# A change to a kernel

A Trainium2 kernel in raw Bass. Each change is traced through the code before it is run; then its result is given, and at the end why.

## The inputs

From the reference program:

~~~python
kernel_name = 'mk_flamingo_gated_d1_seqx_r4_4b00b1'
~~~

The reference program's inputs, by name, type and shape:

~~~text
x: float32 [8, 256, 512]
fside_S2_0: float32 [256]
ctx_2048: float32 [8, 256, 512]
g_xattn: float32 [1]
g_ffn: float32 [1]
L0_xattn_k: float32 [32, 512]
L0_ffn_router_w: float32 [512, 8]
L0_ffn_gate_w: float32 [8, 512, 1024]
L0_ffn_up_w: float32 [8, 512, 1024]
L0_ffn_down_w: float32 [8, 1024, 512]
~~~

## The kernel

This version passes the check below. Parts that the changes do not touch are left out, as marked.

~~~python
import concourse.bass as bass
from concourse import mybir
from contextlib import ExitStack
def flamingo_layer_kernel(
    nc: bass.Bass,
    x_rows: bass.AP,
    x_back: bass.AP,
    ctx_cols: bass.AP,
    ctx_back: bass.AP,
    skip: bass.AP,
    g_xattn: bass.AP,
    g_ffn: bass.AP,
    k: bass.AP,
    router_w: bass.AP,
    gate_w: bass.AP,
    up_w: bass.AP,
    down_w: bass.AP,
    out: bass.AP,
):
    f32 = mybir.dt.float32
    f32r = mybir.dt.float32r
    i32 = mybir.dt.int32
    bf16 = mybir.dt.bfloat16
    ALU = mybir.AluOpType
    ACT = mybir.ActivationFunctionType
    AX = mybir.AxisListType.X
    P = 128
    G, _, L = x_rows.shape
    H = k.shape[0]
    J = 8
    NB = P // (2 * J)
    LB = L // P
    COL = NB * J * J
    E, _, I = gate_w.shape
    IB = I // P
    TILES = G + E + 1
    G1 = G - 2
    SPARE = 2
    GS = G - 6
    SPACE = G1 + E + SPARE * E
    FILL = 3
    EPS = 1e-5
    ROWS = G * P
    NOBODY = 2 * ROWS
    KPAD = P + L
    ROW = L + 16
    CH = 4
    CW = LB * I // CH
    MW = CH * CW
    kparts = nc.dram_tensor("kparts", [H, 2, KPAD], f32)
    x2_dram = nc.dram_tensor("x2_dram", [G, P, L], f32)
    sorted_x = nc.dram_tensor("sorted_x", [FILL * (G - 2) * P, ROW], f32)
# ... lines 53 to 55 left out
    def put(name, shape, dt=f32, at=None):
        size = 4
        for n in shape[1:]:
            size *= n
        size = (size + 31) // 32 * 32
        if at is None:
            at = place
        t = nc.alloc_sbuf_tensor_at(name, shape, dt, offset=at[0])
        at[0] += size
        return t
# ... lines 66 to 96 left out
    raw_at = place[0]
    raw = put("raw", [P, CH, CW])
    gate_at = place[0]
    gate = put("gate", [P, 4 * MW], f32r)
# ... lines 101 to 135 left out
    kv_lo = [put(f"kv_lo{u}", [P, 2, LB * COL], f32r, pair_at[u]) for u in range(2)]
    assert pair_at[0][0] <= gate_at + slot and pair_at[1][0] <= up_at + slot
    xn_rows = put("xn_rows", [P, G * (L + 1) + ROW - L - 1], f32, [up_at + slot])
    xn_all = xn_rows[:, 0:G * (L + 1)].rearrange("p (g n) -> p g n", n=L + 1)
# ... lines 140 to 145 left out
    xn2T = put("xn2T", [P, LB, P], f32, half[1])
    assert half[0][0] <= down_at + slot and half[1][0] <= up_at
    assert up_at + slot + 4 * (G * (L + 1) + ROW - L - 1) <= down_at
    chosen = put("chosen", [P, GS, P], f32, [down_at])
# ... lines 150 to 199 left out
    with ctx:
        def sem(name):
            return ctx.enter_context(nc.semaphore(name))
        psum = [ctx.enter_context(nc.psum_tensor(f"bank{n}", [P, 512], f32)) for n in range(4)]
        pairs = [ctx.enter_context(nc.psum_tensor(f"pair{n}", [P, 1024], f32)) for n in range(2)]
# ... lines 205 to 230 left out
        s_x2st = [sem(f"s_x2st{n}") for n in range(2)]
        s_wraw = [sem(f"s_wraw{n}") for n in range(CH)]
        s_one = sem("s_one")
        s_xtr0 = sem("s_xtr0")
        s_xT0 = sem("s_xT0")
        s_xlo0 = sem("s_xlo0")
        s_wup = [sem(f"s_wup{n}") for n in range(CH)]
        s_whi = sem("s_whi")
        s_var1 = sem("s_var1")
        s_sd1 = sem("s_sd1")
# ... lines 241 to 256 left out
        s_add2 = sem("s_add2")
        s_att = sem("s_att")
        s_x2 = sem("s_x2")
        s_var2 = sem("s_var2")
# ... lines 261 to 280 left out
        def wait(eng, s, value):
            if isinstance(value, int) and value <= 0:
                return
            eng.wait_ge(s, value)
        def stages(eng, body):
            for g in range(4):
                body(g, g % 2, g // 2)
            with eng.Fori(2, G // 2 - 1) as pair:
                body(2 * pair, 0, pair)
                body(2 * pair + 1, 1, pair)
            body(G - 2, 0, G // 2 - 1)
            body(G - 1, 1, G // 2 - 1)
        def blk(g, size=1):
            if isinstance(g, int):
                return slice(g * size, (g + 1) * size)
            return bass.ds(g * size, size)
        def known(g, test):
            return test(g) if isinstance(g, int) else True
        s_ready = [sem(f"s_ready_{n}") for n in ("gate", "up", "down")]
        def weight_chunk(kind, e, c):
            if kind < 2:
                w = gate_w if kind == 0 else up_w
                return w[blk(e), c * P:(c + 1) * P, :].rearrange("o p n -> (o p) n")
            rows = down_w[blk(e), 2 * c * P:(2 * c + 2) * P, :]
            return rows.rearrange("o (k p) n -> p (o k) n", p=P)
        def raw_chunk(kind, c):
            return raw[:, c, :] if kind < 2 else raw[:, c, :].rearrange("p (k n) -> p k n", k=2)
        GATE, UP, DOWN = range(3)
        ROUTE_STEPS = (4, 20, 24, 28, 41)
        def step(dve, n, instruction):
            instruction.then_inc(s_route, 1)
            dve.wait_ge(s_route, n)
        def pick_experts(dve, part, a, b):
            n = 0 if part == 0 else ROUTE_STEPS[1]
            V = nc.vector
# ... lines 316 to 325 left out
        def count_first(pe):
            pe.wait_ge(s_kv, 2 * G)
            pe.wait_ge(s_hot, 1)
            nc.tensor.matmul(v_bank[:, 0:(G1 + 1) * E], upper_b[:, :],
                             hot[:, 0:G1 + 1, :].rearrange("p g e -> p (g e)"), start=True, stop=False)
            for g in range(G1):
                nc.tensor.matmul(v_bank[:, (g + 1) * E:(G1 + 1) * E], ones_b[:, :],
                                        hot[:, g, :].unsqueeze(1).broadcast_to([P, G1 - g, E]),
                                        start=False, stop=False)
            for g in range(GS):
                last = nc.tensor.matmul(taken_bank, ones_b[:, :], hot[:, g, :], start=False, stop=(g == GS - 1))
            last.then_inc(s_cnt, 1)
        def count_last(pe):
            pe.wait_ge(s_hot, 2)
            nc.tensor.matmul(psum[2][:, 0:3 * E], upper_b[:, :],
                             hot[:, G1:G + 1, :].rearrange("p g e -> p (g e)"), start=True, stop=False)
            for g in range(2):
                last = nc.tensor.matmul(psum[2][:, (g + 1) * E:3 * E], ones_b[:, :],
                                        hot[:, G1 + g, :].unsqueeze(1).broadcast_to([P, 2 - g, E]),
                                        start=False, stop=(g == 1))
            last.then_inc(s_cnt, 1)
        def places_first(dve):
            n = ROUTE_STEPS[0]
            V = nc.vector
# ... lines 350 to 372 left out
        def choose(dve, groups):
            for g in groups:
                nc.vector.tensor_scalar(chosen[:, g, :], count_up[:, :], pos_f[:, g:g + 1], None, ALU.is_equal)\
                    .then_inc(s_choice, 1)
        def places_last(dve):
            n = ROUTE_STEPS[2]
            V = nc.vector
# ... lines 380 to 390 left out
        def tile_table(dve):
            n = ROUTE_STEPS[3]
            V = nc.vector
# ... lines 394 to 418 left out
        def scatter(eng, groups):
            for g in groups:
                nc.gpsimd.indirect_dma_start(
                    out=sorted_x[:, :], out_offset=bass.IndirectOffsetOnAxis(ap=pos[:, g:g + 1], axis=0),
                    in_=xn_rows[:, g * (L + 1):g * (L + 1) + ROW], in_offset=None).then_inc(s_scat, 16)
        def load_matrix(eng, kind, e, before=None, q_before=0):
            for c in range(CH):
                if before is not None:
                    eng.wait_ge(s_ready[before], q_before * CH + (c + 1))
                eng.dma_start(raw_chunk(kind, c), weight_chunk(kind, e, c)).then_inc(s_wraw[c], 16)
        def slot_parts(kind, slot, c):
            if kind == 2:
                return down_hi[:, c * CW:(c + 1) * CW], down_lo[:, c * CW:(c + 1) * CW]
            w = gate if kind == 0 else up
            o = slot * 2 * MW + c * CW
            return w[:, o:o + CW], w[:, o + MW:o + MW + CW]
        def first_raw(kind, c):
            return raw[:, c, :] if kind == GATE else up_raw[c][:, :]
        def first_high_parts(act, kind, chunks):
            for c in chunks:
                act.wait_ge(s_wraw[c] if kind == GATE else s_wup[c], 16)
                nc.scalar.activation(slot_parts(kind, 0, c)[0], first_raw(kind, c), ACT.Copy).then_inc(s_whi, 1)
        def first_low_parts(dve, kind, chunks):
            for c in chunks:
                hi, lo = slot_parts(kind, 0, c)
                dve.wait_ge(s_whi, kind * CH + c + 1)
                nc.vector.tensor_tensor(lo, first_raw(kind, c), hi.bitcast(f32), ALU.subtract)\
                    .then_inc(s_ready[kind], 1)
        gate_bank = pairs[0]
        up_bank = pairs[1]
# ... lines 449 to 480 left out
        FIRST = 5
        def tiles(eng, body):
            eng.wait_ge(s_tab, 1)
            prior = eng.value_load(n_used[0:1, 0:1], min_val=G - 2, max_val=TILES - 2)
            last = eng.value_load(n_used[0:1, 1:2], min_val=G - 1, max_val=TILES - 1)
            body(0)
            with eng.Fori(1, TILES - 1) as t:
                with eng.If(t < last):
                    body(t)
            return last, prior
        def half_of(t, n):
            return t[:, n * (LB // 2):(n + 1) * (LB // 2), :].rearrange("p b t -> p (b t)")
        def flat(t):
            return t[:, :, :].rearrange("p b t -> p (b t)")
        with nc.Block() as block:
            @block.sync
            def _(eng):
                def rows(dram, g):
                    return dram[blk(g), :, :].rearrange("o p n -> (o p) n")
                def load_x(g, u, n):
                    wait(eng, s_xn, g - 1)
                    eng.dma_start(x_in[:, u, :], rows(x_back, g)).then_inc(s_x[u], 16)
                def load_cK(g, u):
                    wait(eng, s_kv, 2 * (g - 1))
                    eng.dma_start(cK[:, u, :], rows(ctx_back, g)).then_inc(s_cK[u], 16)
                def load_cT(g, u):
                    wait(eng, s_p, (g - 1) * 2 * LB)
                    wait(eng, s_skp, g - 1)
                    eng.dma_start(cT[:, u, :], rows(ctx_cols, g)).then_inc(s_c[u], 16)
                def load_t(g, u):
                    wait(eng, s_y, g * 2 * LB - 2 * LB)
                    back = bass.AP(kparts, 4 * g * KPAD + 1, [[1, P], [KPAD, 4], [1, L]])
                    eng.dma_start(strip[u][:, :, :].bitcast(f32), back).then_inc(s_t[u], 16)
                def load_t_first():
                    for hh, done in enumerate((s_tfirst, s_t[0])):
                        back = bass.AP(kparts, 2 * hh * KPAD + 1, [[1, P], [KPAD, 2], [1, L]])
                        eng.dma_start(strip[0][:, 2 * hh:2 * hh + 2, :].bitcast(f32), back).then_inc(done, 16)
                def store_x2(g, u):
                    eng.wait_ge(s_x2, g + 1)
                    eng.dma_start(rows(x2_dram, g), x_res[:, u, :]).then_inc(s_x2st[u], 16)
                def fill_rows(g):
                    eng.dma_start(sorted_x[blk(g - 1, FILL * P), :].rearrange("(k p) n -> p k n", p=P),
                                  fill[:, :].unsqueeze(1).broadcast_to([P, FILL, ROW])).then_inc(s_zfill, 16)
                def stage(g, u, n):
# ... lines 525 to 537 left out
                    if known(g, lambda g: 1 <= g < G - 1):
                        fill_rows(g)
                    if isinstance(g, int) and g == G - 1:
                        eng.wait_ge(s_khi, 2 * G)
                        eng.wait_ge(s_klo, 2 * G)
                        eng.wait_ge(s_skip, 2 * G)
                        load_matrix(eng, GATE, 0)
                        eng.wait_ge(s_y, (G - 1) * 2 * LB)
                        eng.wait_ge(s_att, G - 1)
                        eng.wait_ge(s_xn, G)
                        for c in range(CH):
                            eng.dma_start(up_raw[c][:, :], weight_chunk(UP, 0, c)).then_inc(s_wup[c], 16)
                eng.dma_start(k_raw[:, :], k).then_inc(s_kin, 16)
                load_x(0, 0, 0)
# ... lines 552 to 568 left out
                eng.wait_ge(s_pos, 2)
                load_matrix(eng, DOWN, 0, GATE, 0)
                load_matrix(eng, GATE, 1, DOWN, 0)
                load_matrix(eng, UP, 1, GATE, 1)
                def load_three(q, before, q_before):
                    load_matrix(eng, GATE, q + 2, before, q_before)
                    load_matrix(eng, UP, q + 2, GATE, q + 2)
                    load_matrix(eng, DOWN, q + 1, UP, q + 2)
                load_three(0, UP, 1)
                with eng.Fori(1, E - 2) as q:
                    load_three(q, DOWN, q)
                load_matrix(eng, DOWN, E - 1, DOWN, E - 2)
                for u in range(2):
                    eng.wait_ge(s_x2st[u], 16 * (G // 2))
            @block.gpsimd
            def _(eng):
# ... lines 585 to 612 left out
                def skip_first(g, u, hh):
                    h = 2 * g + hh
                    eng.wait_ge(s_kv, h + 1)
                    wait(eng, s_skw, g - 1)
                    v = vc[:, u, :].rearrange("p (a r) -> p a r", r=2 * J)[:, :, hh * J:(hh + 1) * J]
                    same = kv[:, hh, :].rearrange("p (a d) -> p a d", d=J * J)[:, :, ::J + 1]
                    s_g = skip_b[:, blk(g, 2 * J)][:, hh * J:(hh + 1) * J]
                    nc.gpsimd.tensor_tensor(v, same, s_g.unsqueeze(1).broadcast_to([P, LB * NB, J]), ALU.mult)\
                        .then_inc(s_skip, 1)
                def kv_low(g, u, hh):
                    h = 2 * g + hh
                    eng.wait_ge(s_khi, h + 1)
                    wait(eng, s_y, (h - 3) * LB)
                    nc.gpsimd.tensor_tensor(kv_lo[u][:, hh, :], kv[:, hh, :], kv_hi[u][:, hh, :].bitcast(f32),
                                            ALU.subtract).then_inc(s_klo, 1)
                def skip_last(g, u, n):
                    eng.wait_ge(s_skc, g + 1)
                    eng.wait_ge(s_c[u], 16 * (n + 1))
                    wait(eng, s_att, g - 1)
                    nc.gpsimd.tensor_tensor(
                        prod[u][:, J, :].rearrange("p (a h j) -> p a h j", h=2, j=J),
                        cT[:, u, :].rearrange("p (a h j) -> p a h j", h=2, j=J),
                        skip_w[:, u, :, :].unsqueeze(3).broadcast_to([P, LB * NB, 2, J]), ALU.mult)\
                        .then_inc(s_skp, 1)
                def add_pairs(g, u):
                    eng.wait_ge(s_p, (g + 1) * 2 * LB)
                    nc.gpsimd.tensor_tensor(prod[u][:, 0:J // 2, :], prod[u][:, 0:J // 2, :],
                                            prod[u][:, J // 2:J, :], ALU.add).then_inc(s_add, 1)
                def add_first_pairs(g, u):
                    eng.wait_ge(s_p, g * 2 * LB + LB)
                    terms = prod[u][:, 0:J, :].rearrange("p i (a r) -> p i a r", r=2 * J)[:, :, :, 0:J]
                    nc.gpsimd.tensor_tensor(terms[:, 0:J // 2], terms[:, 0:J // 2], terms[:, J // 2:J], ALU.add)\
                        .then_inc(s_add, 1)
                def before_conv(g, u):
                    for hh in range(2):
                        if isinstance(g, int) and g == 0 and hh == 0:
                            eng.wait_ge(s_small, 32)
                            eng.wait_ge(s_klo, 1)
                        skip_first(g, u, hh)
                        if not isinstance(g, int) or g > 0 or hh > 0:
                            kv_low(g, u, hh)
                        if isinstance(g, int) and g == 1 and hh == 0:
                            add_first_pairs(0, 0)
                def stage(g, u, n):
                    if known(g, lambda g: g >= 2):
                        add_pairs(g - 1, 1 - u)
                    if known(g, lambda g: g >= 1):
                        skip_last(g - 1, 1 - u, n - 1 + u)
                    if known(g, lambda g: g < G - 1):
                        before_conv(g + 1, 1 - u)
# ... lines 663 to 674 left out
                def after(place, *waits):
                    for s, value in waits:
                        wait(eng, s, value)
                    nc.gpsimd.tensor_tensor(mark_pool[:, place:place + 1], one, one, ALU.mult)
                def low_x(t):
                    eng.wait_ge(s_xT, t + 1)
                    if not isinstance(t, int):
                        nc.gpsimd.tensor_tensor(flat(xT_lo), xT_raw[:, :], flat(xT_hi).bitcast(f32),
                                                ALU.subtract).then_inc(s_xlo, 1)
                    wait(eng, s_held, t)
                    nc.gpsimd.tensor_tensor(id_next[:, :], xs[:, L:L + 1], one, ALU.mult).then_inc(s_next, 1)
                def out_rows(t):
                    eng.wait_ge(s_ys, t + 1)
                    eng.wait_ge(s_x2s, 16 * (t + 1))
                    nc.gpsimd.tensor_tensor(ys[:, :], ys[:, :], x2s[:, :], ALU.add).then_inc(s_yadd, 1)
                    after(1, (s_yadd, t + 1))
                    nc.gpsimd.indirect_dma_start(
                        out=out.rearrange("g p n -> (g p) n"),
                        out_offset=bass.IndirectOffsetOnAxis(ap=id_rows[:, 0:1], axis=0),
                        in_=ys[:, :], in_offset=None, bounds_check=ROWS - 1, oob_is_err=False).then_inc(s_out, 16)
                def tile(t):
                    eng.wait_ge(s_next, t + 1)
                    nc.gpsimd.tensor_tensor(id_held[:, :], id_next[:, :], one, ALU.mult).then_inc(s_held, 1)
                    if not isinstance(t, int):
                        eng.wait_ge(s_silu, t + 1)
                        eng.wait_ge(s_upc, t + 1)
# ... lines 701 to 721 left out
                last, prior = tiles(eng, tile)
                after(0, (s_next, last + 1), (s_ready[DOWN], E * CH))
                nc.gpsimd.tensor_copy(id_end[:, :], id_next[:, :]).then_inc(s_id_end, 1)
                nc.gpsimd.memset(x2s_end[:, :], 0.0).then_inc(s_id_end, 1)
# ... lines 726 to 739 left out
            def _(act):
                def root1(g):
                    act.wait_ge(s_var1, g + 1)
                    nc.scalar.activation(sd1[:, :], ve1[:, :], ACT.Sqrt).then_inc(s_sd1, 1)
                def norm(dst, src, rs, nb, done):
                    nc.scalar.activation(dst, src, ACT.Identity, bias=nb[:, 0:1], scale=rs[:, 0:1]).then_inc(done, 1)
                def norm1(g, u):
                    act.wait_ge(s_nb1, g + 1)
                    wait(act, s_vtr, g)
                    norm(xn[:, :], x_in[:, u, :], rs1, nb1, s_xn)
                def norm2(g, u):
                    act.wait_ge(s_nb2, g + 1)
                    wait(act, s_x2tr, g - 1)
                    wait(act, s_xnc, g - 1)
                    norm(xn2[:, u, :], x_res[:, u, :], rs2, nb2, s_xn2)
                def xn2_out(g, u):
                    act.wait_ge(s_xn2, g + 1)
                    nc.scalar.activation(xn_all[:, blk(g), 0:L].rearrange("p o n -> p (o n)"), xn2[:, u, :],
                                         ACT.Copy).then_inc(s_xnc, 1)
                def k_high():
                    act.wait_ge(s_kin, 16)
                    nc.scalar.activation(k_hi[:, :], k_raw[:, :], ACT.Copy).then_inc(s_khalf, 1)
                def kv_high(g, u, hh):
                    h = 2 * g + hh
                    act.wait_ge(s_kv, h + 1)
                    wait(act, s_y, (h - 3) * LB)
                    nc.scalar.activation(kv_hi[u][:, hh, :], kv[:, hh, :], ACT.Copy).then_inc(s_khi, 1)
                def logits_out(g):
                    act.wait_ge(s_log, g + 1)
                    if known(g, lambda g: g < G - 2):
                        act.wait_ge(s_skf, g + 3)
                    nc.scalar.activation(logits[:, blk(g), :].rearrange("p o e -> p (o e)"), log_bank, ACT.Copy)\
                        .then_inc(s_logc, 1)
                def skip_out(g, u):
                    act.wait_ge(s_skf, g + 1)
                    wait(act, s_skp, g - 1)
                    nc.scalar.activation(skip_w[:, u, :, :].rearrange("p a h -> p (a h)"), skip_bank, ACT.Copy)\
                        .then_inc(s_skc, 1)
                def root2(g):
                    act.wait_ge(s_var2, g + 1)
                    nc.scalar.activation(sd2[:, :], ve2[:, :], ACT.Sqrt).then_inc(s_sd2, 1)
                def xn2T_out(g):
                    act.wait_ge(s_x2tr, g + 1)
                    wait(act, s_log, g)
                    nc.scalar.activation(xn2T[:, :, :].rearrange("p b t -> p (b t)"), x2T_bank, ACT.Copy)\
                        .then_inc(s_xn2T, 1)
                def stage(g, u, n):
                    more = known(g, lambda g: g < G - 1)
                    before = known(g, lambda g: g >= 1)
                    if known(g, lambda g: g >= 2):
                        xn2T_out(g - 2)
                    if more:
                        kv_high(g + 1, 1 - u, 0)
                    if known(g, lambda g: g >= 2):
                        logits_out(g - 2)
                    skip_out(g, u)
                    if more:
                        kv_high(g + 1, 1 - u, 1)
                    if known(g, lambda g: g < G - 2):
                        root1(g + 2)
                        norm1(g + 2, u)
                    if isinstance(g, int) and g == G - 1:
                        act.wait_ge(s_y, (G - 1) * 2 * LB)
                        first_high_parts(act, GATE, range(2))
                    if before:
                        root2(g - 1)
                        norm2(g - 1, 1 - u)
                        xn2_out(g - 1, 1 - u)
                    if isinstance(g, int) and g == G - 1:
                        first_high_parts(act, GATE, range(2, CH))
                act.dma_start(skip_b[:, :], bass.AP(skip.tensor, 0, [[0, P], [1, G * 2 * J]])).then_inc(s_small, 16)
                k_high()
                act.dma_start(router[:, :, :], router_w.rearrange("(b p) e -> p b e", p=P)).then_inc(s_small, 16)
                act.dma_start(tanh_x[:, :], bass.AP(g_xattn.tensor, 0, [[0, P], [1, 1]])).then_inc(s_gates, 16)
                root1(0)
                norm1(0, 0)
                act.dma_start(tanh_f[:, :], bass.AP(g_ffn.tensor, 0, [[0, P], [1, 1]])).then_inc(s_gates, 16)
                root1(1)
                norm1(1, 1)
                for n, (outer, done) in enumerate(((s_kv0, s_khi0), (s_kv, s_khi))):
                    some = slice(n * LB * COL // 2, (n + 1) * LB * COL // 2)
                    act.wait_ge(outer, 1)
                    nc.scalar.activation(kv_hi[0][:, 0, some], kv[:, 0, some], ACT.Copy).then_inc(done, 1)
                kv_high(0, 0, 1)
                act.wait_ge(s_gates, 32)
                nc.scalar.activation(tanh_x[:, :], tanh_x[:, :], ACT.Tanh).then_inc(s_tanh, 1)
                nc.scalar.activation(tanh_f[:, :], tanh_f[:, :], ACT.Tanh).then_inc(s_tanh, 1)
                stages(act, stage)
                xn2T_out(G - 2)
                logits_out(G - 2)
                act.wait_ge(s_y, G * 2 * LB)
                first_high_parts(act, UP, range(CH))
                root2(G - 1)
                norm2(G - 1, 1)
                xn2T_out(G - 1)
                xn2_out(G - 1, 1)
                logits_out(G - 1)
                nc.scalar.activation(mark_act[:, :], ones[:, 0:1], ACT.Silu)
                for n, (turned, done) in enumerate(((s_xtr0, s_xT0), (s_xtr, s_xT))):
                    act.wait_ge(turned, 1)
                    nc.scalar.activation(half_of(xT_hi_first, n), picked[n][:, 0:L // 2], ACT.Copy)\
                        .then_inc(done, 1)
                def load(t):
                    if not isinstance(t, int) or t > 1:
                        act.wait_ge(s_next, t)
                    at = at_one[0:1, 0:1] if isinstance(t, int) and t == 1 else tile_at[0:1, blk(t)]
                    place = bass.ds(act.value_load(at, min_val=0,
                                                   max_val=(FILL * (G - 2) - 1) * P), P)
                    act.dma_start(xs[:, :], sorted_x[place, 0:L + 1]).then_inc(s_xs, 16)
                def x_parts(t):
                    act.wait_ge(s_xtr, t + 1)
                    nc.scalar.activation(flat(xT_hi), x_bank[:, :], ACT.Copy)
                    wait(act, s_xlo, t)
                    nc.scalar.activation(xT_raw[:, :], x_bank[:, :], ACT.Copy).then_inc(s_xT, 1)
                def out_tile(t):
                    act.wait_ge(s_down, t + 1)
                    wait(act, s_out, 16 * t)
                    nc.scalar.activation(ys[:, :], out_bank[:, :], ACT.Copy, scale=tanh_f[:, 0:1]).then_inc(s_ys, 1)
                def tile(t):
                    if not isinstance(t, int):
                        act.wait_ge(s_gate, t + 1)
                        nc.scalar.activation(hid[:, :], gate_bank[:, :], ACT.Silu).then_inc(s_silu, 1)
                    if isinstance(t, int):
                        act.wait_ge(s_xtr, 2)
                        nc.scalar.activation(flat(xT_hi), x_bank[:, :], ACT.Copy).then_inc(s_xT, 1)
                        act.wait_ge(s_hid, 1)
                        nc.scalar.activation(mark_act[:, :], ones[:, 0:1], ACT.Copy).then_inc(s_upc, 1)
                    else:
                        act.wait_ge(s_up, t + 1)
                        wait(act, s_hlo, t)
                        nc.scalar.activation(mid[:, :], up_bank[:, :], ACT.Copy).then_inc(s_upc, 1)
                        x_parts(t + 1)
                    if known(t, lambda t: t > 0):
                        out_tile(t - 1)
                    load(t + 2)
                    act.wait_ge(s_htr, t + 1)
                    act.wait_ge(s_hid, t + 1)
                    for n in range(2):
                        nc.scalar.activation(hT_hi[:, n * LB:(n + 1) * LB, :].rearrange("p b t -> p (b t)"),
                                             h_bank[n][:, :], ACT.Copy)
                    for n in range(2):
                        last = nc.scalar.activation(mid[:, n * 512:(n + 1) * 512], h_bank[n][:, :], ACT.Copy)
                    last.then_inc(s_hT, 1)
                act.wait_ge(s_gate, 1)
                nc.scalar.activation(hid[:, :], gate_bank[:, :], ACT.Silu).then_inc(s_silu, 1)
                act.wait_ge(s_scat, 16 * G)
                act.wait_ge(s_one, 1)
                load(1)
                act.dma_start(id_first[:, :], sorted_x[0:P, L:ROW]).then_inc(s_id_first, 16)
                last, prior = tiles(act, tile)
                act.wait_ge(s_gate, last + 1)
                nc.scalar.activation(hid[:, :], gate_bank[:, :], ACT.Silu).then_inc(s_silu, 1)
                act.wait_ge(s_htr, last + 1)
                for n in range(2):
                    nc.scalar.activation(hT_hi_end[:, n * LB:(n + 1) * LB, :].rearrange("p b t -> p (b t)"),
                                         h_bank[n][:, :], ACT.Copy).then_inc(s_hi_end, 1)
                act.wait_ge(s_xs, 16 * last + 16)
                out_tile(prior)
            @block.vector
            def _(dve):
                def norm_first(src, mv, ve, done, steps, g):
                    nc.vector.bn_stats(stats[:, :], src).then_inc(steps, 1)
                    dve.wait_ge(steps, 3 * g + 1)
                    nc.vector.tensor_copy(mark_dve[:, :], stats[:, 0:1])
                    nc.vector.bn_aggr(mv[:, :], stats[:, :]).then_inc(steps, 1)
                    dve.wait_ge(steps, 3 * g + 2)
                    nc.vector.tensor_scalar(ve[:, :], mv[:, 1:2], EPS, None, ALU.add).then_inc(done, 1)
                def norm_last(mv, sd, rs, nb, s_sd, s_norm, done, steps, g):
                    dve.wait_ge(s_sd, g + 1)
                    wait(dve, s_norm, g)
                    nc.vector.reciprocal(rs[:, :], sd[:, :]).then_inc(steps, 1)
                    dve.wait_ge(steps, 3 * g + 3)
                    nc.vector.tensor_scalar(nb[:, :], mv[:, 0:1], rs[:, 0:1], -1.0, ALU.mult, ALU.mult)\
                        .then_inc(done, 1)
                def ln1(g, u, n):
                    dve.wait_ge(s_x[u], 16 * (n + 1))
                    norm_first(x_in[:, u, :], mv1, ve1, s_var1, s_ln1, g)
                    norm_last(mv1, sd1, rs1, nb1, s_sd1, s_xn, s_nb1, s_ln1, g)
                def k_low():
                    dve.wait_ge(s_khalf, 1)
                    nc.vector.tensor_tensor(k_lo[:, :], k_raw[:, :], k_hi[:, :].bitcast(f32), ALU.subtract)\
                        .then_inc(s_kpart, 1)
                def outer(g, u, n, hh):
                    h = 2 * g + hh
                    if hh == 0:
                        dve.wait_ge(s_vtr, g + 1)
                        dve.wait_ge(s_cK[u], 16 * (n + 1))
                    wait(dve, s_khi, h - 1)
                    wait(dve, s_klo, h - 1)
                    wait(dve, s_skip, h - 1)
                    v = v_bank.rearrange("p (a r) -> p a r", r=2 * J)[:, :, hh * J:(hh + 1) * J]
                    c = cK[:, u, :].rearrange("p (a r) -> p a r", r=2 * J)[:, :, hh * J:(hh + 1) * J]
                    nc.vector.tensor_tensor(
                        kv[:, hh, :].rearrange("p (a i j) -> p a i j", i=J, j=J),
                        v.unsqueeze(3).broadcast_to([P, LB * NB, J, J]),
                        c.unsqueeze(2).broadcast_to([P, LB * NB, J, J]), ALU.mult).then_inc(s_kv, 1)
                def first_outer():
                    dve.wait_ge(s_vtr, 1)
                    dve.wait_ge(s_cK[0], 16)
                    a = LB * NB // 2
                    v = v_bank.rearrange("p (a r) -> p a r", r=2 * J)[:, :, 0:J]
                    c = cK[:, 0, :].rearrange("p (a r) -> p a r", r=2 * J)[:, :, 0:J]
                    both = kv[:, 0, :].rearrange("p (a i j) -> p a i j", i=J, j=J)
                    for n, done in enumerate((s_kv0, s_kv)):
                        some = slice(n * a, (n + 1) * a)
                        nc.vector.tensor_tensor(both[:, some], v[:, some].unsqueeze(3).broadcast_to([P, a, J, J]),
                                                c[:, some].unsqueeze(2).broadcast_to([P, a, J, J]), ALU.mult)\
                            .then_inc(done, 1)
                def first_low():
                    a = LB * COL // 2
                    for n, (high, done) in enumerate(((s_khi0, s_klo0), (s_khi, s_klo))):
                        some = slice(n * a, (n + 1) * a)
                        dve.wait_ge(high, 1)
                        nc.vector.tensor_tensor(kv_lo[0][:, 0, some], kv[:, 0, some],
                                                kv_hi[0][:, 0, some].bitcast(f32), ALU.subtract).then_inc(done, 1)
                def product(g, u, n, hh, lb):
                    h = 2 * g + hh
                    if hh == 0 and lb == 0:
                        dve.wait_ge(s_c[u], 16 * (n + 1))
                        wait(dve, s_att, g - 1)
                    dve.wait_ge(s_y, h * LB + lb + 1)
                    c = cT[:, u, lb * P:(lb + 1) * P].rearrange("p (b r) -> p b r", r=2 * J)
                    c = c[:, :, hh * J:(hh + 1) * J].unsqueeze(3).broadcast_to([P, NB, J, J])
                    dst = prod[u][:, 0:J, lb * P:(lb + 1) * P].rearrange("p i (b r) -> p b i r", r=2 * J)
                    nc.vector.tensor_tensor(dst[:, :, :, hh * J:(hh + 1) * J],
                                            y_bank[lb][:, :].rearrange("p (b i j) -> p b i j", i=J, j=J),
                                            c, ALU.mult).then_inc(s_p, 1)
                def residual(g, u, n):
                    if isinstance(g, int) and g == 0:
                        dve.wait_ge(s_tanh, 2)
                    dve.wait_ge(s_att, g + 1)
                    dve.wait_ge(s_r[u], 16 * (n + 1))
                    nc.vector.scalar_tensor_tensor(out=x_res[:, u, :], in0=att_bank, scalar=tanh_x[:, 0:1],
                                                   in1=x_res[:, u, :], op0=ALU.mult, op1=ALU.add)\
                        .then_inc(s_x2, 1)
                def ln2_first(g, u):
                    dve.wait_ge(s_x2, g + 1)
                    norm_first(x_res[:, u, :], mv2, ve2, s_var2, s_ln2, g)
                def ln2_last(g):
                    norm_last(mv2, sd2, rs2, nb2, s_sd2, s_xn2, s_nb2, s_ln2, g)
                def add_last_pairs(g, u):
                    dve.wait_ge(s_add, G + 1 if g > 0 else 1)
                    dve.wait_ge(s_p, (g + 1) * 2 * LB)
                    terms = prod[u][:, 0:J, :].rearrange("p i (a r) -> p i a r", r=2 * J)[:, :, :, J:2 * J]
                    nc.vector.tensor_tensor(terms[:, 0:J // 2], terms[:, 0:J // 2], terms[:, J // 2:J], ALU.add)\
                        .then_inc(s_add, 1)
                def add_fours(g, u):
                    dve.wait_ge(s_add, G + 2 if isinstance(g, int) and g == G - 1 else g + 2)
                    nc.vector.tensor_tensor(prod[u][:, 0:2, :], prod[u][:, 0:2, :], prod[u][:, 2:4, :], ALU.add)\
                        .then_inc(s_add2, 1)
                def skip_sum(g, u):
                    dve.wait_ge(s_skip, 2 * (g + 1))
                    wait(dve, s_skf, g - 1)
                    nc.vector.tensor_reduce(skip_r[:, u, :, :],
                                            vc[:, u, :].rearrange("p (a h i) -> p a h i", h=2, i=J), AX, ALU.add)\
                        .then_inc(s_skw, 1)
                def stage(g, u, n):
                    more = known(g, lambda g: g < G - 1)
                    before = known(g, lambda g: g >= 1)
                    final = isinstance(g, int) and g == G - 1
                    product(g, u, n, 0, 0)
                    product(g, u, n, 0, 1)
                    skip_sum(g, u)
                    if more:
                        outer(g + 1, 1 - u, n + u, 0)
                    product(g, u, n, 0, 2)
                    if isinstance(g, int) and g == 1:
                        add_last_pairs(0, 0)
                    if before:
                        add_fours(g - 1, 1 - u)
                    if more:
                        outer(g + 1, 1 - u, n + u, 1)
                    if final:
                        pick_experts(dve, 0, 0, G1)
                    product(g, u, n, 0, 3)
                    if known(g, lambda g: g < G - 2):
                        ln1(g + 2, u, n + 1)
                    if before:
                        residual(g - 1, 1 - u, n - 1 + u)
                    product(g, u, n, 1, 0)
                    if final:
                        places_first(dve)
                    if before:
                        ln2_first(g - 1, 1 - u)
                        ln2_last(g - 1)
                    product(g, u, n, 1, 1)
                    if final:
                        dve.wait_ge(s_count_up, 1)
                        dve.wait_ge(s_att, G - 1)
                        choose(dve, range(3))
                    product(g, u, n, 1, 2)
                    if final:
                        choose(dve, range(3, 7))
                    product(g, u, n, 1, 3)
                k_low()
                ln1(0, 0, 0)
                ln1(1, 1, 0)
                first_outer()
                first_low()
                outer(0, 0, 0, 1)
                stages(dve, stage)
                add_last_pairs(G - 1, 1)
                first_low_parts(dve, GATE, range(1))
                residual(G - 1, 1, G // 2 - 1)
                ln2_first(G - 1, 1)
                ln2_last(G - 1)
                choose(dve, range(7, GS))
                first_low_parts(dve, GATE, range(1, CH - 1))
                pick_experts(dve, 1, G1, G)
                first_low_parts(dve, GATE, range(CH - 1, CH))
                for n, (high, done) in enumerate(((s_xT0, s_xlo0), (s_xT, s_xlo))):
                    dve.wait_ge(high, 1)
                    nc.vector.tensor_tensor(half_of(xT_lo_first, n), picked[n][:, 0:L // 2],
                                            half_of(xT_hi_first, n).bitcast(f32), ALU.subtract).then_inc(done, 1)
                places_last(dve)
                first_low_parts(dve, UP, range(CH))
                tile_table(dve)
                def split_matrix(kind, slot, count, chunks=range(CH)):
                    for c in chunks:
                        hi, lo = slot_parts(kind, slot, c)
                        dve.wait_ge(s_wraw[c], count * 16)
                        nc.vector.tensor_copy(hi, raw[:, c, :]).then_inc(s_whi, 1)
                        dve.wait_ge(s_whi, count * CH + (c + 1))
                        nc.vector.tensor_tensor(lo, raw[:, c, :], hi.bitcast(f32), ALU.subtract)\
                            .then_inc(s_ready[kind], 1)
                dve.wait_ge(s_att, G)
                dve.wait_ge(s_xtr, 1)
                split_matrix(DOWN, 0, 2, range(1))
                dve.wait_ge(s_silu, 1)
                dve.wait_ge(s_up, 1)
                nc.vector.tensor_tensor(hid[:, :], hid[:, :], up_bank[:, :], ALU.mult).then_inc(s_hid, 1)
                dve.wait_ge(s_xT, 2)
                nc.vector.tensor_tensor(flat(xT_lo), x_bank[:, :], flat(xT_hi).bitcast(f32), ALU.subtract)\
                    .then_inc(s_xlo, 1)
                split_matrix(DOWN, 0, 2, range(1, CH))
                for u in range(2):
                    dve.wait_ge(s_x2st[u], 16 * (G // 2))
                dve.wait_ge(s_log, G)
                split_matrix(GATE, 1, 3)
                dve.wait_ge(s_scat, 16 * G)
                split_matrix(UP, 1, 4)
                with dve.Fori(0, E // 2 - 1) as pair:
                    for u in range(2):
                        q = 2 * pair + u
                        end = dve.value_load(end_q[0:1, blk(q)], min_val=1, max_val=TILES)
                        dve.wait_ge(s_gate, end)
                        split_matrix(GATE, u, 3 * q + FIRST)
                        dve.wait_ge(s_up, end)
                        split_matrix(UP, u, 3 * q + (FIRST + 1))
                        dve.wait_ge(s_down, end)
                        split_matrix(DOWN, 0, 3 * q + (FIRST + 2))
                end = dve.value_load(end_q[0:1, E - 2:E - 1], min_val=1, max_val=TILES)
                dve.wait_ge(s_down, end)
                split_matrix(DOWN, 0, 3 * E - 1)
                last = dve.value_load(n_used[0:1, 1:2], min_val=G - 1, max_val=TILES - 1)
                dve.wait_ge(s_silu, last + 1)
                dve.wait_ge(s_up, last + 1)
                nc.vector.tensor_tensor(hid[:, :], hid[:, :], up_bank[:, :], ALU.mult).then_inc(s_hid_end, 1)
                for n in range(2):
                    dve.wait_ge(s_hi_end, n + 1)
                    nc.vector.tensor_tensor(hT_lo_end[:, n * LB:(n + 1) * LB, :].rearrange("p b t -> p (b t)"),
                                            h_bank[n][:, :], hT_hi_end[:, n * LB:(n + 1) * LB, :]
                                            .rearrange("p b t -> p (b t)").bitcast(f32), ALU.subtract)\
                        .then_inc(s_lo_end, 1)
                dve.wait_ge(s_down_end, 1)
                dve.wait_ge(s_x2s_end, 16)
                nc.vector.scalar_tensor_tensor(out=ys_end[:, :], in0=x_bank[:, :], scalar=tanh_f[:, 0:1],
                                               in1=x2s_end[:, :], op0=ALU.mult, op1=ALU.add).then_inc(s_ys_end, 1)
            @block.tensor
            def _(pe):
                def transposes(bank, src, done):
                    for b in range(LB):
                        last = nc.tensor.transpose(bank[:, b * P:(b + 1) * P], src(slice(b * P, (b + 1) * P)),
                                                   ident[:, :])
                    last.then_inc(done, 1)
                def keep_busy(n):
                    for _ in range(n):
                        nc.tensor.transpose(y_bank[3][:, 0:P], ident[:, :], ident[:, :])
                def v_in(g):
                    pe.wait_ge(s_xn, g + 1)
                    wait(pe, s_kv, 2 * g)
                    transposes(v_bank, lambda cols: xn[:, cols], s_vtr)
                def conv(g, u, n, hh, blocks):
                    h = 2 * g + hh
                    for lb in blocks:
                        halves = isinstance(g, int) and h == 0
                        if lb == 0:
                            pe.wait_ge(s_klo0 if halves else s_klo, h + 1)
                            if halves:
                                pe.wait_ge(s_tfirst, 16)
                            elif hh == 0 or isinstance(g, int) and g == 0:
                                pe.wait_ge(s_t[u], 16 * (n + 1))
                        if halves and lb == LB // 2:
                            pe.wait_ge(s_klo, 1)
                        wait(pe, s_p, (h - 1) * LB + lb + 1)
                        for mb in range(lb + 1):
                            d = lb - mb
                            for n, (t, v) in enumerate(((0, kv_hi), (0, kv_lo), (1, kv_hi))):
                                last = nc.tensor.matmul(
                                    y_bank[lb][:, :], strip[u][:, 2 * hh + t, d * P:(d + 1) * P],
                                    v[u][:, hh, mb * COL:(mb + 1) * COL],
                                    start=(mb == 0 and n == 0), stop=(mb == lb and n == 2))
                        last.then_inc(s_y, 1)
                def logits_of(g):
                    pe.wait_ge(s_xn2T, g + 1)
                    wait(pe, s_logc, g)
                    pe.wait_ge(s_skc, min(g + 2, G) if isinstance(g, int) else g + 2)
                    for b in range(LB):
                        last = nc.tensor.matmul(log_bank, xn2T[:, b, :], router[:, b, :],
                                                start=(b == 0), stop=(b == LB - 1))
                    last.then_inc(s_log, 1)
                def skip_turn(g, u):
                    pe.wait_ge(s_skw, g + 1)
                    wait(pe, s_skc, g)
                    nc.tensor.matmul(skip_bank, flip[:, :], skip_r[:, u, :, :].rearrange("p a h -> p (a h)"),
                                     start=True, stop=True).then_inc(s_skf, 1)
                def sum_heads(g, u):
                    if isinstance(g, int) and g == G - 1:
                        pe.wait_ge(s_add, G + 2)
                    else:
                        pe.wait_ge(s_add2, g + 1)
                    pe.wait_ge(s_skp, g + 1)
                    wait(pe, s_x2, g)
                    terms = [0, 1, 2, 3, J] if isinstance(g, int) and g == G - 1 else [0, 1, J]
                    for lb in range(LB):
                        for i in terms:
                            last = nc.tensor.matmul(att_bank[:, lb * P:(lb + 1) * P],
                                                    prod[u][:, i, lb * P:(lb + 1) * P], ident[:, :],
                                                    start=(i == 0), stop=(i == J), is_transpose=True)
                    last.then_inc(s_att, 1)
                def x2_in(g, u):
                    pe.wait_ge(s_xn2, g + 1)
                    wait(pe, s_xn2T, g)
                    transposes(x2T_bank, lambda cols: xn2[:, u, cols], s_x2tr)
                def stage(g, u, n):
                    before = known(g, lambda g: g >= 1)
                    conv(g, u, n, 0, (0, 1, 2))
                    if isinstance(g, int) and g == 0:
                        v_in(1)
                    if known(g, lambda g: g >= 2):
# ... lines 1180 to 1184 left out
                    conv(g, u, n, 1, (0,))
                    if isinstance(g, int) and g == G - 1:
                        count_first(pe)
                    conv(g, u, n, 1, (1, 2, 3))
# ... lines 1189 to 1196 left out
                def expert_of(t):
                    return pe.value_load(tile_q[0:1, blk(t)], min_val=0, max_val=E - 1)
                def x_in_array(t):
                    pe.wait_ge(s_xs, 16 * t)
                    wait(pe, s_xT, t)
                    for b in range(LB):
                        last = nc.tensor.transpose(x_bank[:, b * P:(b + 1) * P], xs[:, b * P:(b + 1) * P],
                                                   ident[:, :])
                    last.then_inc(s_xtr, 1)
                def take(groups, blocks=range(LB), done=None):
                    for g in groups:
                        pe.wait_ge(s_choice, g + 1)
                        for b in blocks:
                            n, c = divmod(b, LB // 2)
                            last = nc.tensor.matmul(picked[n][:, c * P:(c + 1) * P], xn_all[:, g, b * P:(b + 1) * P],
                                                    chosen[:, g, :], start=(g == 0 and c == 0),
                                                    stop=(g == GS - 1 and c == LB // 2 - 1))
                    if done is not None:
                        last.then_inc(done, 1)
                def project_half(bank, weights, slot, x, half, first=None):
                    x_hi, x_lo = x
                    for b in range(LB):
                        hi = slot * (2 * MW) + (b * I + half * 512)
                        lo = slot * (2 * MW) + (MW + b * I + half * 512)
                        if first is not None:
                            pe.wait_ge(s_ready[first], b + 1)
                        if first == GATE and b == LB // 2:
                            pe.wait_ge(s_xlo, 1)
                        for n, (a, o) in enumerate(((x_hi, hi), (x_hi, lo), (x_lo, hi))):
                            last = nc.tensor.matmul(bank[:, half * 512:(half + 1) * 512], a[:, b, :],
                                                    weights[:, bass.ds(o, 512)],
                                                    start=(b == 0 and n == 0), stop=(b == LB - 1 and n == 2))
                    return last
                def project(bank, weights, slot, done):
                    for half in range(I // 512):
                        last = project_half(bank, weights, slot, (xT_hi, xT_lo), half)
                    last.then_inc(done, 1)
                x_first = (xT_hi_first, xT_lo_first)
                def down_part(bank, hi, lo, blocks):
                    for b in blocks:
                        for n, (a, w) in enumerate(((hi, down_hi), (hi, down_lo), (lo, down_hi))):
                            last = nc.tensor.matmul(bank[:, :], a[:, b, :], w[:, b * 512:(b + 1) * 512],
                                                    start=(b == 0 and n == 0), stop=(b == IB - 1 and n == 2))
                    return last
                def down(t):
                    q = expert_of(t)
                    pe.wait_ge(s_hlo, t + 1)
                    wait(pe, s_ys, t)
                    for c in range(CH):
                        pe.wait_ge(s_ready[DOWN], q * CH + (c + 1))
                        last = down_part(out_bank, hT_hi, hT_lo, (2 * c, 2 * c + 1))
                    last.then_inc(s_down, 1)
                def turn_hid():
                    for b in range(IB):
                        last = nc.tensor.transpose(h_bank[b // LB][:, (b % LB) * P:(b % LB + 1) * P],
                                                   hid[:, b * P:(b + 1) * P], ident[:, :])
                    last.then_inc(s_htr, 1)
                def front_of_first():
                    pe.wait_ge(s_xlo0, 1)
                    pe.wait_ge(s_x2, G)
                    project_half(gate_bank, gate, 0, x_first, 0, GATE)
                    project_half(gate_bank, gate, 0, x_first, 1).then_inc(s_gate, 1)
                    pe.wait_ge(s_logc, G)
                    project_half(up_bank, up, 0, x_first, 0, UP)
                    project_half(up_bank, up, 0, x_first, 1).then_inc(s_up, 1)
                    x_in_array(1)
                def tile(t):
                    if isinstance(t, int):
                        pe.wait_ge(s_hid, 1)
                        turn_hid()
# ... lines 1267 to 1270 left out
                    wait(pe, s_silu, t)
                    pe.wait_ge(s_ready[GATE], (q + 1) * CH)
                    project(gate_bank, gate, slot, s_gate)
                    wait(pe, s_upc, t)
                    pe.wait_ge(s_ready[UP], (q + 1) * CH)
                    project(up_bank, up, slot, s_up)
                    x_in_array(t + 1)
# ... lines 1278 to 1300 left out
                pe.wait_ge(s_silu, end)
                pe.wait_ge(s_ready[GATE], E * CH)
                project(gate_bank, gate, slot, s_gate)
                pe.wait_ge(s_upc, end)
                pe.wait_ge(s_ready[UP], E * CH)
                project(up_bank, up, slot, s_up)
                pe.wait_ge(s_hlo, end)
                pe.wait_ge(s_ys, prior)
                pe.wait_ge(s_ready[DOWN], E * CH)
                down_part(out_bank, hT_hi, hT_lo, range(2))
                pe.wait_ge(s_hid_end, 1)
# ... lines 1312 to 1319 left out
_NAMES = {
# ... lines 1321 to 1324 left out
def kernel(**inputs):
# ... lines 1326 to 1331 left out
    def by_group(a):
        a = np.asarray(a).reshape(nb, groups, 16, length).transpose(1, 0, 2, 3)
        return a.reshape(groups, nb * 16, length)
# ... lines 1335 to 1343 left out
    for name, a in arrays.items():
        arrays[name] = a = np.ascontiguousarray(a)
        args.append(nc.dram_tensor(name, a.shape, mb.dt.from_np(a.dtype), kind="ExternalInput").ap())
    args.append(nc.dram_tensor("out", arrays["x_rows"].shape, mb.dt.float32, kind="ExternalOutput").ap())
# ... lines 1348 to 1351 left out
~~~

## The check

Each version is built for the chip and then run in the instruction-level simulator with its race detector on. The run must end, and the outputs must be finite and agree with the reference within bounds. A version can fail by a data race, a semaphore race, a deadlock, NaN or inf, wrong values, a read of memory that it has not written, or a refusal by the build. The simulator fills memory that was never written with NaN and refuses most reads of bytes that still belong to an earlier tile.

## Change 1, to the kernel above

~~~diff
--- before.py
+++ after.py
@@ -839,6 +839,12 @@
                     act.wait_ge(turned, 1)
                     nc.scalar.activation(half_of(xT_hi_first, n), picked[n][:, 0:L // 2], ACT.Copy)\
                         .then_inc(done, 1)
+                def first_high_down(chunks):
+                    act.wait_ge(s_att, G)
+                    act.wait_ge(s_ready[UP], CH)
+                    for c in chunks:
+                        act.wait_ge(s_wraw[c], 32)
+                        nc.scalar.activation(slot_parts(DOWN, 0, c)[0], raw[:, c, :], ACT.Copy).then_inc(s_whi, 1)
                 def load(t):
                     if not isinstance(t, int) or t > 1:
                         act.wait_ge(s_next, t)
@@ -880,6 +886,7 @@
                     for n in range(2):
                         last = nc.scalar.activation(mid[:, n * 512:(n + 1) * 512], h_bank[n][:, :], ACT.Copy)
                     last.then_inc(s_hT, 1)
+                first_high_down(range(2))
                 act.wait_ge(s_gate, 1)
                 nc.scalar.activation(hid[:, :], gate_bank[:, :], ACT.Silu).then_inc(s_silu, 1)
                 act.wait_ge(s_scat, 16 * G)
@@ -1058,7 +1065,8 @@
                     for c in chunks:
                         hi, lo = slot_parts(kind, slot, c)
                         dve.wait_ge(s_wraw[c], count * 16)
-                        nc.vector.tensor_copy(hi, raw[:, c, :]).then_inc(s_whi, 1)
+                        if not (isinstance(count, int) and count == 2 and c < 2):
+                            nc.vector.tensor_copy(hi, raw[:, c, :]).then_inc(s_whi, 1)
                         dve.wait_ge(s_whi, count * CH + (c + 1))
                         nc.vector.tensor_tensor(lo, raw[:, c, :], hi.bitcast(f32), ALU.subtract)\
                             .then_inc(s_ready[kind], 1)
~~~

### Trace

1. The hunks, in order.
 - Hunk 1 adds `first_high_down(chunks)` on ScalarE. It waits on `s_att`, `s_ready[UP]` and `s_wraw[c]`, reads `raw[:, c, :]`, writes `down_hi` and increments `s_whi`.
 - Hunk 2 calls it with `range(2)` before `act.wait_ge(s_gate, 1)` and the first Silu.
 - Hunk 3 makes `split_matrix` skip VectorE's `tensor_copy` when `count` is the integer 2 and `c < 2`. The wait on `s_whi` and the subtraction stay.

2. Which calls does the skip reach? Integer counts are 2 (DOWN, in two calls), 3, 4 and `3 * E - 1`; the last equals 2 only for E = 1, and the kernel uses experts 0 and 1. Loop counts such as `3 * q + FIRST` come from a `Fori` variable and are not integers. The skip covers DOWN chunks 0 and 1 only, which are the two that ScalarE now makes. No chunk is lost or made twice.

3. Count `s_whi`. `first_high_parts` gives 4 for GATE and 4 for UP, all on ScalarE, so the value is 8. The new chunks give 9 and 10. VectorE waits for `2*4+1` = 9 at chunk 0 and 10 at chunk 1, then makes chunks 2 and 3, giving 11 and 12. Can VectorE's chunk-2 increment arrive before ScalarE's second and satisfy 10? It stands behind the wait for 10. Chunk 0 of GATE slot 1 expects 13, as before. Each threshold has a single producer.

4. Is the raw data there? `s_wraw[c]` reaches 16 with the GATE load and 32 with `load_matrix(eng, DOWN, 0, GATE, 0)`; UP's first load uses `s_wup`. The wait for 32 is the full increment of the second DMA, which the Trainium skill's DMA page requires before landed data is read. The next load into `raw[c]` waits for `s_ready[DOWN]` at c+1. VectorE posts that after its subtraction, itself behind `s_whi` 9+c. Thus ScalarE's read precedes the overwrite, and 48 cannot arrive before the wait for 32 has passed.

5. Does writing `down_hi` early hit older tenants? `chosen` is placed at `[down_at]` and is read by PE in `take`. VectorE formerly wrote `down_hi` behind `s_att` G and `s_xtr` 1. The helper names only `s_att`; where is `s_xtr`? The preceding ScalarE loop over `((s_xtr0, s_xT0), (s_xtr, s_xT))` contains `act.wait_ge(turned, 1)`, and its second trip waits on `s_xtr`. The same ordering is already held by this engine.

6. Other tenants: `assert half[0][0] <= down_at + slot` shows that an earlier buffer may reach there, and the placements of `up_raw` and `prod` are left out. UP's raw chunks are read by ScalarE itself and by VectorE's `first_low_parts(dve, UP, ...)`, whose fourth increment is `s_ready[UP]` = 4, exactly what is awaited. PE's reads of `prod` end with `s_att` = G. The last `xn2T` reads precede `s_log` G, which ScalarE consumed in `logits_out(G - 1)`. `xn_rows` is asserted to end at or before `down_at`. Only scratch of `tile_table`, whose lines are left out, stands between the old order and the new; no printed line puts it in `down_hi`.

7. Can ScalarE's new stop form a cycle? It needs `s_ready[UP]` = 4. VectorE reaches that through `s_xT0`/`s_xT`, `s_whi` up to 8 and the routing, with ScalarE's visible shares already issued. The DOWN load needs `s_pos` 2 and `s_ready[GATE]`; chunk 1 does not depend on `s_ready[DOWN]`. VectorE's wait for 9 precedes its `s_silu` wait, while ScalarE issues 9 and 10 before Silu, needing nothing later from VectorE. PE may stop in `x_in_array(1)` for `s_xs`, issued by ScalarE after Silu. ScalarE's two new chunks and VectorE's chunk 0 do not wait for that transpose: VectorE's `s_xtr` 1 is the earlier increment. The path runs forward.

8. Are the operands legal and the values the same? Copy from float32 SBUF `[P, CW]` to float32r `[P, CW]` is the form `first_high_parts` uses. The Trainium skill's ScalarE page puts cheap functions such as copy in every table set, so Silu's set serves. The low part is the raw value minus the stored high part, so any rounding difference is compensated. PE reads `down_hi` behind `s_ready[DOWN]`, which follows `s_whi`, so both writers are ordered before it.

9. No fault appears in the printed lines. The riskiest access is ScalarE's write of `down_hi` over `chosen` and other former buffers; the earlier `act.wait_ge(turned, 1)` on `s_xtr`, with `act.wait_ge(s_ready[UP], CH)` and `act.wait_ge(s_att, G)`, closes it. The remaining doubt is the hidden placement of scratch. The forecast is a pass.

Verdict before the run: it passes the check (chance of passing: 85 in 100).

### Result

The version passed the check. It also gave the right result on a Trainium2 chip.

## Why change 1 passed

A near version failed with a data race:

~~~text
RaceCondition: Single-core race (core 0)
WRITE(down_hi_83) without proper synchronization with prior op READ(up_raw0_119) which is DVE instruction #455, but this WRITE is only synchronized with DVE instructions through #452.
Prior Instruction I-2095 : DVE TensorTensor wait:S[s_whi]>=5 out=[dt.float32r@up_82_set+4096:[[16384, 128], [1, 1024]]] in=[dt.float32@up_raw0_119_set:[[1024, 128], [1, 1024]], dt.float32@up_82_set:[[16384, 128], [1, 1024]]] op=AluOpType.subtract  update:S[s_ready_up]++1
[cut]
~~~

From that version to this one:

~~~diff
--- before.py
+++ after.py
@@ -842,4 +842,5 @@
                 def first_high_down(chunks):
                     act.wait_ge(s_att, G)
+                    act.wait_ge(s_ready[UP], CH)
                     for c in chunks:
                         act.wait_ge(s_wraw[c], 32)
@@ -886,5 +887,5 @@
                         last = nc.scalar.activation(mid[:, n * 512:(n + 1) * 512], h_bank[n][:, :], ACT.Copy)
                     last.then_inc(s_hT, 1)
-                first_high_down(range(CH - 1))
+                first_high_down(range(2))
                 act.wait_ge(s_gate, 1)
                 nc.scalar.activation(hid[:, :], gate_bank[:, :], ACT.Silu).then_inc(s_silu, 1)
@@ -1065,5 +1066,5 @@
                         hi, lo = slot_parts(kind, slot, c)
                         dve.wait_ge(s_wraw[c], count * 16)
-                        if not (isinstance(count, int) and count == 2 and c < CH - 1):
+                        if not (isinstance(count, int) and count == 2 and c < 2):
                             nc.vector.tensor_copy(hi, raw[:, c, :]).then_inc(s_whi, 1)
                         dve.wait_ge(s_whi, count * CH + (c + 1))
~~~

The most fragile point is the moved write. ScalarE now fills `down_hi` in `first_high_down`, over bytes where `up_raw` still has a reader on another engine: VectorE's `first_low_parts(dve, UP, range(CH))`.

The message from the near version names this pair. The earlier op is a DVE subtract that waits for `S[s_whi]>=5` (UP chunk 0, 1 * 4 + 0 + 1), reads `up_raw0` and then posts `S[s_ready_up]++1`. The write of `down_hi` was ordered with DVE only through #452, while that read is #455. The order through #452 likely came by way of `s_pos`, which gates the DOWN load; its increments are not printed.

Three places differ. The one that orders this pair is `act.wait_ge(s_ready[UP], CH)`; the other two only hand chunk 2 back to VectorE. Each UP subtract adds one and CH is 4, so the wait passes only after all four reads of `up_raw` have completed. The message shows the overlap of `down_hi` with `up_raw0`; the printed placements do not.

In the kernel before the change VectorE made `down_hi` itself, after those subtracts on its own queue. With the write on ScalarE, VectorE's own waits between those subtracts and the write no longer cover it, and the Trainium skill's overview page says the engines synchronise only through semaphores. The counts hold too: ScalarE brings `s_whi` to 9 and 10, the values VectorE awaits.

The trace in hindsight. Step 6 decided it: it named the UP raw chunks, their VectorE reader and "exactly what is awaited", and the near version's message confirms that this overlap is real. 

Recounted: `s_whi` runs 8, then 9 and 10 from ScalarE, 11 and 12 from VectorE, and GATE slot 1 awaits 13.

Steps 5 and 6 leaned on left-out lines, among them who first increments `s_xtr`, where `up_raw` and `prod` lie and the scratch of `tile_table`. Step 7 leaned on the increments of `s_pos`. The pass settles, for the simulated run, that no scratch collides and no cycle forms; the separate chip run gave the right result.

To carry over. When a write moves to another engine, list every earlier tenant of its bytes and see that the new engine's waits cover the completion of the last accesses to each, on every engine that made them.
